# A change to a kernel

A Trainium2 kernel in raw Bass. Each change is traced through the code before it is run; then its result is given, and at the end why.

## The inputs

The reference program's inputs, by name, type and shape:

~~~text
x: float32 [3125, 64]
src: int32 [53125]
dst: int32 [53125]
edge_attr_8: float32 [53125, 8]
L0_gnn_Wq: float32 [64, 64]
L0_gnn_bq: float32 [64]
L0_gnn_Wk: float32 [64, 64]
L0_gnn_bk: float32 [64]
L0_gnn_Wv: float32 [64, 64]
L0_gnn_bv: float32 [64]
L0_gnn_Wo: float32 [64, 64]
L0_gnn_bo: float32 [64]
L1_gnn_W_P_w: float32 [64, 128]
L1_gnn_W_P_b: float32 [128]
L1_gnn_W_pos: float32 [1, 128]
L1_gnn_qT: float32 [2, 128, 128]
L1_gnn_kT: float32 [2, 128, 128]
L1_gnn_vT: float32 [2, 128, 128]
L1_gnn_ln_scale: float32 [2, 128]
L1_gnn_ln_bias: float32 [2, 128]
L1_gnn_inv_w: float32 [128, 64]
L1_gnn_inv_b: float32 [64]
~~~

## The kernel

This version passes the check below. Parts that the changes do not touch are left out, as marked.

~~~python
from contextlib import ExitStack
import concourse.bass as bass
from concourse import mybir
P = 128
N = 3125
E = 53125
D0, H0 = 64, 8
DM, H1 = 128, 4
LAYERS = 2
NB = -(-N // P)
NPAD = NB * P
TG = 4
SLOTS = 4
RING = 10
HI = 32
W0P = 2 + H0
VW0 = D0 + H0
PB = 512 // VW0
BIG = 1.0e38
CB = 4
EC = -(-E // P)
TAIL = E - (EC - 1) * P
EG = 4
# ... lines 24 to 29 stand in the diff
FAR = -1000
EARLY, BESIDE, BETWEEN = 104, 0, 8
PC = EC // 4
C = -(-NB // CB)
OWN = [(c, range(c * CB, min(c * CB + CB, NB))) for c in range(C)]
# ... lines 35 to 41 stand in the diff
    ALU = mybir.AluOpType
    ACT = mybir.ActivationFunctionType
    AX = mybir.AxisListType
    ds = bass.ds
    ctx = ExitStack()
    with ctx:
        def sb(name, shape, dt=f32):
            return ctx.enter_context(nc.sbuf_tensor(name, shape, dt))
        def dram(name, shape, dt=f32):
            return nc.dram_tensor(name, shape, dt, kind="Internal").ap()
        def sem(name):
            return ctx.enter_context(nc.semaphore(name))
        def sems(name, n):
            return [sem(f"{name}{k}") for k in range(n)]
        sorted_d = dram("sorted_d", [P * T, W0P])
        grouped_d = dram("grouped_d", [P * T, 2], i32)
        segT0_d = dram("segT0_d", [T, P], bf16)
        segT1_d = dram("segT1_d", [T, P], bf16)
        kv0_d = dram("kv0_d", [NPAD, 2 * D0])
        kv1_d = [dram(f"kv1_{l}_d", [NPAD, 2 * DM]) for l in range(LAYERS)]
        ident = sb("ident", [P, P])
        ident16 = sb("ident16", [P, P], f16)
        ones_below = sb("ones_below", [P, 2 * P])
        ones, below = ones_below[:, 0:P], ones_below[:, P:2 * P]
        above = sb("above", [P, P])
        after = sb("after", [P, P])
        iota = sb("iota", [P, P])
        iota16 = sb("iota16", [P, P], f16)
        ones16 = sb("ones16", [P, P], f16)
        node = sb("node", [P, 1])
        S0 = sb("S0", [P, T, W0P])
        rows0 = sb("rows0", [P, EC], i32)
        gate0 = sb("gate0", [P, T + 1])
        blk_bc = gate0[:, 0:T]
        seg0 = sb("seg0", [P, T])
        tiles = sb("tiles", [P, T], i32)
        blk0, off0, blk1 = tiles[0:1, :], tiles[32:33, :], tiles[64:65, :]
        span0 = sb("span0", [1, HI], i32)
        pay1 = sb("pay1", [P, EC, 2], i32)
        rows1 = sb("rows1", [P, EC], i32)
        S1 = sb("S1", [P, T, 2], i32)
        seg1 = gate0[:, 0:T]
        arena = sb("arena", [P, T * D0 + 256])
        work = sb("work", [P, 5632])
        def taker(tensor, taken):
            at = [taken]
            def take(*shape, dt=f32):
                size = 1
                for n in shape:
                    size *= n
                words = size if dt in (f32, i32) else -(-size // 2)
                ap = tensor[:, at[0]:at[0] + words]
                at[0] += words
                if dt is not f32:
                    ap = ap.bitcast(dt)[:, 0:size]
                if len(shape) == 2:
                    ap = ap.rearrange("p (a b) -> p a b", a=shape[0])
                if len(shape) == 3:
                    ap = ap.rearrange("p (a b c) -> p a b c", a=shape[0], b=shape[1])
                return ap
            return take
        take = taker(arena, 18944)
        src1, dst1 = take(EC, dt=i32), take(EC, dt=i32)
# ... lines 105 to 117 stand in the diff
        lane_i = take(QUAD * EG, dt=i32)
        cnt, incl, seed = take(P)[0:HI], take(P)[0:HI], take(P)[0:HI]
        look = take(4)[0:HI]
        look16 = take(2, dt=f16)[0:HI]
        per_lane = take(QUAD * EG)
        tiles_i = take(2, dt=i32)[0:HI, 0:1]
        tiles_f, ends0 = (take(1)[0:HI] for _ in range(2))
        ge0 = take(T)[0:HI]
        iota_t = take(T)[0:HI]
        step0 = take(3, T)[32:33]
        attr = work[:, P:P + EC * H0].rearrange("p (a b) -> p a b", a=EC)
        kvst = attr.rearrange("p a b -> p (a b)")[:, 0:NB * 2 * D0].rearrange("p (a b) -> p a b", a=NB)
        take = taker(arena, 0)
        A1 = take(NB, EC, dt=f16)
        M1 = take(NB, PC)
        hs_early = A1.rearrange("p a b -> p (a b)").bitcast(f32)[:, 0:NB * D0].rearrange("p (a b) -> p a b", a=NB)
        sq_early = A1.rearrange("p a b -> p (a b)").bitcast(f32)[:, NB * D0:2 * NB * D0].rearrange("p (a b) -> p a b", a=NB)
        ones1 = take(EC)
        place_f = take(EC)
        blk_i, place1, hi1, lo1 = (take(EC, dt=i32) for _ in range(4))
        blk_f = take(EC, dt=f16)
# ... lines 139 to 144 stand in the diff
        emb = take(NB, DM)
        res = take(NB, DM)
        embT = take(2, CB * P)
        dev = take(2, CB, DM)
        qkv = take(NB, 3 * DM)
        hs, sq = take(NB, D0), take(NB, D0)
        more_kv = [take(TG, 2 * DM) for _ in range(RING - SLOTS)]
        diff = work[:, 0:P]
        take = taker(work, 0)
        RT = take(2, TG * P)
        segb = take(4, BC * P, dt=bf16)
        prod = take(2, TG, DM)
        vw = take(3, TG, DM)
        take = taker(work, 2 * TG * P)
        bwd = take(H0 + 1, T + 2)
        take = taker(work, 2 * TG * P + 4 * BC * P // 2 + 2 * TG * DM)
        vw0 = take(2, TG, VW0)
        xs = sb("xs", [P, NB, D0])
        mean = sb("mean", [P, NB])
        var = sb("var", [P, NB])
        W0 = sb("W0", [D0 + 1, 3 * D0])
        Wo = sb("Wo", [D0 + 1, D0])
        Wp = sb("Wp", [D0 + 2, DM])
        W1 = sb("W1", [P, LAYERS, 3, DM])
        lns = sb("lns", [P, LAYERS])
        lnb = sb("lnb", [P, LAYERS])
        lns_bc = sb("lns_bc", [P, DM])
        lnb_bc = sb("lnb_bc", [P, DM])
        invw = sb("invw", [P, D0])
        invb = sb("invb", [P, D0])
        eps = sb("eps", [P, 1])
        kv = sb("kv", [P, SLOTS, TG, 2 * DM])
        ring = [kv[:, n, :, :] for n in range(SLOTS)] + more_kv
# ... lines 178 to 182 left out
        q0 = chunks[:, 0:NB * D0].rearrange("p (a b) -> p a b", a=NB)
        take = taker(chunks, 0)
        chunk_f, chunk_b = take(H0 + 1, NB), take(H0 + 1, NB)
        meets, whole = take(NB), take(NB)
        meets_h, whole_h = take(H0, NB), take(H0, NB)
        CH = NB * H0 // 2
        carry = take(2, 2, P)[0:CH]
        link = take(2, P)[0:CH]
        lines = work[0:CH, 0:8 * P].rearrange("p (k a e) -> p k a e", k=4, a=2)
        red = sb("red", [P, 2, TG * H0])
        wts = sb("wts", [P, 3, TG, H1])
        rden = sb("rden", [P, NB, H0])
        PS = ctx.enter_context(nc.psum_tensor("PS", [P, 8 * 512], f32))
        banks = [PS[:, n * 512:(n + 1) * 512] for n in range(8)]
        s_turn = sem("s_turn")
        s_const = sem("s_const")
        s_mask = sem("s_mask")
        s_tail = sem("s_tail")
        s_ends = sem("s_ends")
        s_attr = sem("s_attr")
        s_v = sem("s_v")
        s_key = sem("s_key")
        s_oh = sem("s_oh")
        s_ohu = sem("s_ohu")
        s_scan = sem("s_scan")
        s_tiles = sem("s_tiles")
        s_starts = sem("s_starts")
        s_seed = sem("s_seed")
        s_look0 = sem("s_look0")
        s_ge0 = sem("s_ge0")
        s_blk0 = sem("s_blk0")
        s_span = sem("s_span")
# ... lines 215 to 221 stand in the diff
        s_h = sem("s_h")
        s_hs = sem("s_hs")
        s_more = sem("s_more")
        s_row = sem("s_row")
        s_pay = sem("s_pay")
        s_paya = sem("s_paya")
        s_sc0 = sem("s_sc0")
        s_pat = sem("s_pat")
        s_fill = sem("s_fill")
        s_S = sem("s_S")
        s_seg0 = sem("s_seg0")
        s_tot1 = sem("s_tot1")
        s_cnt1 = sem("s_cnt1")
        s_scan1 = sem("s_scan1")
        s_place1 = sem("s_place1")
        s_ge1 = sem("s_ge1")
        s_blk1 = sem("s_blk1")
        s_row1 = sem("s_row1")
        s_sc1 = sem("s_sc1")
        s_x = sem("s_x")
        s_w = sem("s_w")
        s_zero = sem("s_zero")
        s_var = sem("s_var")
        s_std = sem("s_std")
        s_hn = sem("s_hn")
        s_tp = sem("s_tp")
        s_ts = sem("s_ts")
        s_pj = sem("s_pj")
        s_pjs = sem("s_pjs")
        s_tab0 = sem("s_tab0")
        s_t0 = sem("s_t0")
        s_t0s = sem("s_t0s")
# ... lines 254 to 284 left out
        s_en = sem("s_en")
        s_emb = sem("s_emb")
        s_pq = sem("s_pq")
        s_qkv = sem("s_qkv")
        s_tab1 = sem("s_tab1")
        s_clear = sem("s_clear")
        s_dist1 = sem("s_dist1")
        s_R1 = sem("s_R1")
        s_RT1 = sem("s_RT1")
        s_qe1 = sem("s_qe1")
        s_prod1 = sem("s_prod1")
        s_red1 = sem("s_red1")
        s_clip1 = sem("s_clip1")
        s_exp1 = sem("s_exp1")
        s_vw1 = sem("s_vw1")
        s_sum1 = sem("s_sum1")
        s_num = sem("s_num")
        s_var1 = sem("s_var1")
        s_std1 = sem("s_std1")
        s_y = sem("s_y")
        s_yT = sem("s_yT")
        s_fin = sem("s_fin")
        s_add = sem("s_add")
        s_kv0 = sems("s_kv0_", SLOTS)
        s_kv1 = sems("s_kv1_", RING)
        s_segb0 = sems("s_segb0_", 4)
        s_segb1 = sems("s_segb1_", 4)
        vcount = [0]
        def vstep(ins):
            vcount[0] += 1
            ins.then_inc(s_v, 1)
            nc.vector.wait_ge(s_v, vcount[0])
# ... lines 317 to 325 stand in the diff
        BLOCKS0 = banks[7][:, 0:T]
        SPAN = banks[6][0:1, 0:HI]
        COUNTS, BEFORE = banks[7][:, 0:NB], banks[7][:, 32:32 + NB]
        BLOCKS1 = banks[7][:, 0:T]
        def loads_sync(sp):
            most = (EC - 1) * P
            sp.wait_ge(s_tail, 1)
            for to, at in ((src1, src), (dst1, dst)):
                sp.dma_start(to[:, 0:EC - 1], at[0:most].rearrange("(p t) -> p t", p=P)).then_inc(s_ends, 16)
                sp.dma_start(to[0:TAIL, EC - 1:EC], at[most:E].rearrange("(p t) -> p t", t=1)
                             ).then_inc(s_ends, 16)
            load_x(sp)
            sp.dma_start(attr[:, 0:EC - 1, :], edge_attr[0:most].rearrange("(p t) h -> p t h", p=P)
                         ).then_inc(s_attr, 16)
            sp.dma_start(attr[0:TAIL, EC - 1, :], edge_attr[most:E]).then_inc(s_attr, 16)
            load_weights(sp)
            sp.wait_ge(s_pat, 1)
            sp.dma_start(sorted_d.rearrange("(p t) w -> p t w", p=P), S0[:, :, :]).then_inc(s_fill, 16)
            sp.dma_start(grouped_d.rearrange("(p t) w -> p t w", p=P), S1[:, :, :]).then_inc(s_fill, 16)
        def sorted_sync(sp):
            sp.wait_ge(s_sc0, 16 * EC)
            sp.wait_ge(s_tab0, 16 * C)
            sp.dma_start(S0[:, :, :], sorted_d.rearrange("(p t) w -> p t w", p=P)).then_inc(s_S, 16)
        iota_h = iota16[:, 0:HI].unsqueeze(1).to_broadcast([P, EG, HI])
        def onehots(g, b):
            cols = slice(g * EG, g * EG + EG)
            nc.vector.tensor_tensor(A16[:, b, :, :], iota_h, khi[:, cols].unsqueeze(2).to_broadcast([P, EG, HI]),
                                    ALU.is_equal)
            for j in range(EG):
                done = nc.vector.tensor_scalar(B16[:, b, j, :], iota16[:, :], klo[:, g * EG + j:g * EG + j + 1],
                                               None, ALU.is_equal)
            done.then_inc(s_oh, 1)
        def keys_vector(dve):
            dve.wait_ge(s_ends, 64)
            vstep(nc.vector.tensor_scalar(digit_i, dst1, 7, None, ALU.logical_shift_right))
            vstep(nc.vector.tensor_copy(khi, digit_i))
            vstep(nc.vector.tensor_scalar(digit_i, dst1, P - 1, None, ALU.bitwise_and))
            vstep(nc.vector.tensor_copy(klo, digit_i))
            nc.vector.tensor_scalar(keyc, dst1, -2048.0, None, ALU.add).then_inc(s_key, 1)
            dve.wait_ge(s_key, 1)
            dve.wait_ge(s_fill, 32)
            nc.vector.tensor_scalar(S0[:, 0:EC, 0:1], dst1.unsqueeze(2), 1.0, None, ALU.add)
# ... lines 368 to 383 stand in the diff
            nc.vector.tensor_copy(look16[:, 1:2], STARTS)
            vstep(nc.vector.tensor_copy(look[:, 1:2], STARTS))
            nc.vector.tensor_tensor(ends0, look[:, 1:2], tiles_f, ALU.add).then_inc(s_look0, 1)
            dve.wait_ge(s_look0, 1)
# ... lines 388 to 410 stand in the diff
                        group_step(dve, 1 + n // (2 * NB + 1), n % (2 * NB + 1))
                if s == QUAD - 1:
                    rows_vector(dve, q)
        def rows_vector(dve, q):
            more = MORE[q % 2]
            dve.wait_ge(s_first, (q + 1) * QUAD * EG)
            dve.wait_ge(s_more, q + 1)
            vstep(nc.vector.tensor_tensor(place, rank.rearrange("p a b -> p (a b)"),
                                          first.rearrange("p a b -> p (a b)"), ALU.add))
            vstep(nc.vector.reciprocal(per_lane, more[:, :, 0]))
            vstep(nc.vector.scalar_tensor_tensor(ratio, place, 0.5, per_lane, ALU.add, ALU.mult))
            vstep(nc.vector.tensor_copy(lane_i, ratio))
            vstep(nc.vector.tensor_copy(lane, lane_i))
            vstep(nc.vector.tensor_tensor(over, lane, ratio, ALU.is_gt))
            vstep(nc.vector.tensor_tensor(lane, lane, over, ALU.subtract))
            vstep(nc.vector.scalar_tensor_tensor(over, lane, 1.0, more[:, :, 0], ALU.mult, ALU.mult))
            vstep(nc.vector.scalar_tensor_tensor(lane, lane, float(T), over, ALU.mult, ALU.subtract))
            vstep(nc.vector.tensor_tensor(lane, lane, more[:, :, 1], ALU.add))
            nc.vector.tensor_tensor(rows0[:, q * QUAD * EG:(q + 1) * QUAD * EG], lane, place,
                                    ALU.add).then_inc(s_row, 1)
            dve.wait_ge(s_row, q + 1)
        def tables0_vector(dve):
            dve.wait_ge(s_blk0, 1)
            vstep(nc.vector.tensor_scalar(blk_bc, BLOCKS0, float(NB - 1), None, ALU.min))
            nc.vector.tensor_copy(blk0, blk_bc[0:1, :])
            for k in range(3):
                done = nc.vector.tensor_scalar(step0[:, k, :], blk_bc[32:33, :], float(PB * (k + 1)), float(512 - PB * VW0),
                                               ALU.is_ge, ALU.mult)
            vstep(done)
            vstep(nc.vector.tensor_tensor(step0[:, 0, :], step0[:, 0, :], step0[:, 1, :], ALU.add))
            vstep(nc.vector.tensor_tensor(step0[:, 0, :], step0[:, 0, :], step0[:, 2, :], ALU.add))
            vstep(nc.vector.scalar_tensor_tensor(off0, blk_bc[32:33, :], float(VW0), step0[:, 0, :], ALU.mult,
                                                 ALU.add))
# ... lines 444 to 501 stand in the diff
            act.wait_ge(s_attr, 32)
            act.wait_ge(s_fill, 32)
            nc.scalar.copy(S0[:, 0:EC - 1, 2:W0P], attr[:, 0:EC - 1, :])
            nc.scalar.copy(S0[0:TAIL, EC - 1, 2:W0P], attr[0:TAIL, EC - 1, :]).then_inc(s_paya, 1)
            act.wait_ge(s_paya, 1)
# ... lines 507 to 537 stand in the diff
                n = P if c < EC - 1 else TAIL
                gp.indirect_dma_start(
                    out=sorted_d, out_offset=bass.IndirectOffsetOnAxis(ap=rows0[0:n, c:c + 1], axis=0),
                    in_=S0[0:n, c, :], in_offset=None).then_inc(s_sc0, 16)
        def scatter1_gpsimd(gp, columns):
            for t in columns:
                n = P if t < EC - 1 else TAIL
                if t % PC == 0:
                    gp.wait_ge(s_row1, t // PC + 1)
                gp.indirect_dma_start(
                    out=grouped_d, out_offset=bass.IndirectOffsetOnAxis(ap=rows1[0:n, t:t + 1], axis=0),
                    in_=pay1[0:n, t, :], in_offset=None).then_inc(s_sc1, 16)
        def scatters_gpsimd(gp):
            gp.wait_ge(s_fill, 32)
            scatter1_gpsimd(gp, range(EARLY))
            gp.wait_ge(s_pay, 1)
            gp.wait_ge(s_paya, 1)
            at = EARLY
            for q in range(NQ):
                scatter0_gpsimd(gp, q)
                scatter1_gpsimd(gp, range(at, at + BESIDE))
                at += BESIDE
            scatter1_gpsimd(gp, range(at, at + BETWEEN))
        def group_vector(dve):
            vstep(nc.vector.tensor_scalar(blk_i, src1, 7, None, ALU.logical_shift_right))
            vstep(nc.vector.tensor_copy(blk_f, blk_i))
            nc.vector.tensor_scalar(pay1[:, :, 0:1], src1.unsqueeze(2), P - 1, None, ALU.bitwise_and)
            nc.vector.tensor_copy(pay1[:, :, 1:2], dst1.unsqueeze(2))
            nc.vector.memset(ones1, 1.0)
            for b in range(NB):
                done = nc.vector.tensor_scalar(A1[:, b, :], blk_f, float(b), None, ALU.is_equal, ALU.add,
                                               accum_out=tot1[:, b:b + 1])
            done.then_inc(s_tot1, 1)
# ... lines 571 to 574 left out
            vstep(nc.vector.tensor_tensor_scan(end1, ones[:, 0:NB], cnt1, 0.0, ALU.mult, ALU.add))
            vstep(nc.vector.tensor_tensor(base1, end1, cnt1, ALU.subtract))
            vstep(nc.vector.scalar_tensor_tensor(base1, base1, float(P), BEFORE, ALU.mult, ALU.add))
            vstep(nc.vector.tensor_scalar(base1, base1, -1.0, None, ALU.add))
            vstep(nc.vector.scalar_tensor_tensor(sel1, end1[0:NB, :], 1.0, ident[0:NB, 0:NB], ALU.mult,
                                                 ALU.mult, accum_out=endp1))
# ... lines 581 to 585 left out
        def group_step(dve, k, n):
            cols = slice(k * PC, (k + 1) * PC)
            if n < NB:
                if n == 0:
                    since(dve, s_row1, k)
                    if k == 0:
                        dve.wait_ge(s_tot1, 1)
                nc.vector.tensor_tensor_scan(M1[:, n, :], ones1[:, cols], A1[:, n, cols], base1[:, n:n + 1],
                                             ALU.mult, ALU.add).then_inc(s_scan1, 1)
            elif n < 2 * NB:
                b = n - NB
                if b == 0:
                    dve.wait_ge(s_scan1, (k + 1) * NB)
                    vstep(nc.vector.tensor_copy(base1, M1[:, :, PC - 1]))
                nc.vector.tensor_tensor(M1[:, b, :], M1[:, b, :], A1[:, b, cols], ALU.mult).then_inc(s_place1, 1)
            else:
# ... lines 602 to 606 left out
                nc.vector.scalar_tensor_tensor(rows1[:, cols], lo1[:, cols], float(T), hi1[:, cols], ALU.mult,
# ... lines 608 to 620 left out
        def constants_gpsimd(gp):
            kw = dict(allow_small_or_imprecise_dtypes=True)
            nc.gpsimd.memset(src1[:, EC - 1:EC], NPAD)
            nc.gpsimd.memset(dst1[:, EC - 1:EC], NPAD).then_inc(s_tail, 1)
# ... lines 625 to 634 left out
        def constants_vector(dve):
            nc.vector.memset(ones, 1.0)
            nc.vector.memset(ones16[:, :], 1.0)
            nc.vector.memset(zeros16, 0.0)
            dve.wait_ge(s_const, 1)
            nc.vector.tensor_scalar(ident[:, :], diff, 0.0, None, ALU.is_equal)
            nc.vector.tensor_scalar(ident16[:, :], diff, 0.0, None, ALU.is_equal)
            nc.vector.tensor_scalar(below[:, :], diff, 0.0, None, ALU.is_lt)
            nc.vector.tensor_scalar(after[:, :], diff, 1.0, None, ALU.is_equal)
            nc.vector.tensor_scalar(node[:, :], diff[:, 0:1], -1.0, None, ALU.mult)
# ... lines 645 to 675 left out
        def norm_vector(dve, n, dev_h, dev_sq):
# ... lines 677 to 679 left out
            vstep(nc.vector.tensor_scalar(mean[:, :], mean[:, :], 1.0 / D0, None, ALU.mult))
            vstep(nc.vector.tensor_tensor(dev_h, xs[:, :, :],
                                          mean[:, :].unsqueeze(2).to_broadcast([P, NB, D0]), ALU.subtract))
            vstep(nc.vector.tensor_tensor(dev_sq, dev_h, dev_h, ALU.mult))
            vstep(nc.vector.tensor_reduce(var[:, :], dev_sq, AX.X, ALU.add))
            nc.vector.tensor_scalar(var[:, :], var[:, :], 1.0 / D0, 1e-5, ALU.mult, ALU.add).then_inc(s_var, 1)
            dve.wait_ge(s_std, n + 1)
            vstep(nc.vector.reciprocal(var[:, :], var[:, :]))
            vstep(nc.vector.tensor_tensor(dev_h, dev_h,
                                          var[:, :].unsqueeze(2).to_broadcast([P, NB, D0]), ALU.mult))
# ... lines 690 to 693 left out
        def turned_scalar(act, n):
            for c, own in OWN:
                act.wait_ge(s_tp, n * C + c + 1)
                nc.scalar.copy(hT[0:D0, c * CB * P:(own[-1] + 1) * P],
                               banks[c][0:D0, 0:len(own) * P]).then_inc(s_ts, 1)
        def turned_tensor(pe, n, rows_h):
            pe.wait_ge(s_hn, n + 1)
            for c, own in OWN:
                for b in own:
                    done = nc.tensor.transpose(banks[c][0:D0, (b % CB) * P:(b % CB + 1) * P], rows_h[:, b, :],
                                               ident[:, :])
                done.then_inc(s_tp, 1)
            pe.wait_ge(s_ts, (n + 1) * C)
        def project0_tensor(pe):
            pe.wait_ge(s_w, wcount[0])
            for b in range(NB):
                since(pe, s_pjs, b - 3)
                nc.tensor.matmul(banks[b % 4][:, 0:3 * D0], hT[0:D0 + 1, b * P:(b + 1) * P], W0[:, :], start=True,
                                 stop=True).then_inc(s_pj, 1)
        def project0_scalar(act):
            for b in range(NB):
                act.wait_ge(s_pj, b + 1)
                nc.scalar.copy(q0[:, b, :], banks[b % 4][:, 0:D0])
                nc.scalar.copy(kvst[:, b, :], banks[b % 4][:, D0:3 * D0]).then_inc(s_pjs, 1)
# ... lines 718 to 722 left out
        def gather0_gpsimd(gp):
            gp.wait_ge(s_tab0, 16 * C)
            gp.wait_ge(s_S, 16)
            for g in range(NG):
                since(gp, s_prod0, g - SLOTS + 1)
                since(gp, s_vc, g - SLOTS + 1)
# ... lines 729 to 734 left out
        def seg0_vector(dve):
# ... lines 736 to 742 left out
            nc.vector.tensor_scalar(gate0[:, 1:T], gate0[:, 1:T], 2 * BIG, -BIG, ALU.mult, ALU.add).then_inc(s_gate, 1)
            dve.wait_ge(s_t0, 1)
            nc.vector.tensor_copy(segT, banks[7][0:T // 4, :].rearrange("p (a e) -> p a e", a=4)).then_inc(s_t0s, 1)
        def seg_tensor(pe, seg, ready, turned):
            pe.wait_ge(ready, 1)
            n = T // 4
            for a in range(4):
                done = nc.tensor.transpose(banks[7][0:n, a * P:(a + 1) * P], seg[:, a * n:(a + 1) * n],
                                           ident[:, :])
# ... lines 752 to 756 left out
        def spread0_sync(sp):
            for u in range(T // BC):
                since(sp, s_RT0, (u - 3) * (BC // TG))
                sp.dma_start(segb[:, u % 4, :], segT0_d[u * BC:(u + 1) * BC, :].rearrange("t e -> (t e)")
                             .partition_broadcast(P)).then_inc(s_segb0[u % 4], 16)
        def a_vector(dve):
            def one_hot_t(g):
                u = g // (BC // TG)
                dve.wait_ge(s_segb0[u % 4], 16 * (u // 4 + 1))
                since(dve, s_qe0, g - 1)
                at = (g % (BC // TG)) * TG * P
                nc.vector.tensor_scalar(RT[:, g % 2, :], segb[:, u % 4, at:at + TG * P], node[:, 0:1], None,
# ... lines 769 to 772 left out
            for g in range(NG):
# ... lines 774 to 777 left out
                since(dve, s_red0, g - 1)
                nc.vector.tensor_tensor(prod[:, g % 2, :, 0:D0], kv[:, g % SLOTS, :, 0:D0],
                                        banks[g % 2][:, 0:TG * D0].rearrange("p (j c) -> p j c", j=TG),
                                        ALU.mult).then_inc(s_prod0, 1)
                dve.wait_ge(s_prod0, g + 1)
                since(dve, s_lg0, g - 1)
# ... lines 784 to 787 left out
                at = S0[:, g * TG:(g + 1) * TG, 2:W0P]
                nc.vector.scalar_tensor_tensor(
                    at, red[:, g % 2, :].rearrange("p (j h) -> p j h", j=TG), (D0 // H0) ** -0.5, at,
                    ALU.mult, ALU.add).then_inc(s_lg0, 1)
        def load_tensor(table, g, most):
            _, got = nc.values_load_multi_w_load_instructions(
                table[:, g * TG:(g + 1) * TG], min_val=0, max_val=most, engines=[mybir.EngineType.PE])
            return got
        def a_tensor(pe):
            table = q0[:, :, :].rearrange("p b c -> p (b c)")
            for g in range(NG):
                blocks = load_tensor(blk0, g, NB - 1)
                pe.wait_ge(s_RT0, g + 1)
                since(pe, s_prod0, g - 1)
                for j in range(TG):
                    done = nc.tensor.matmul(banks[g % 2][:, j * D0:(j + 1) * D0], RT[:, g % 2, j * P:(j + 1) * P],
                                            table[:, ds(blocks[j] * D0, D0)], start=True, stop=True)
                done.then_inc(s_qe0, 1)
        def a_scalar(act):
            for g in range(NG):
                act.wait_ge(s_kv0[g % SLOTS], 16 * TG * (g // SLOTS + 1))
                nc.scalar.copy(values[:, g * TG:(g + 1) * TG, :], kv[:, g % SLOTS, :, D0:2 * D0]).then_inc(s_vc, 1)
# ... lines 810 to 822 left out
        def max_vector(dve):
# ... lines 824 to 841 left out
            vstep(nc.vector.tensor_scalar(whole, whole, 2 * BIG, -BIG, ALU.mult, ALU.add))
# ... lines 843 to 845 left out
            vstep(nc.vector.tensor_scalar(meets, meets, 2 * BIG, -BIG, ALU.mult, ALU.add))
# ... lines 847 to 867 left out
            for b in range(NB):
                at = fwd[:, 0:H0, ds(places0[b] + 1, 1)]
                vstep(nc.vector.tensor_tensor(at, at, into[:, 0, :, b:b + 1], ALU.max))
                at = bwd[:, 0:H0, ds(places0[b + 1], 1)]
                vstep(nc.vector.tensor_tensor(at, at, into[:, 1, :, b:b + 1], ALU.max))
# ... lines 873 to 876 left out
        def max_tensor(pe):
# ... lines 878 to 880 left out
            def turn(bank, pair):
                for n, rows_h in enumerate(pair):
                    flat = rows_h[:, 0:H0, :].rearrange("p h b -> p (h b)")
                    for k in range(2):
                        done = nc.tensor.transpose(bank[0:CH, (n * 2 + k) * P:(n * 2 + k + 1) * P],
                                                   flat[:, k * CH:(k + 1) * CH], ident[:, :])
# ... lines 887 to 891 left out
            for k in range(2):
                for a in range(2):
                    done = nc.tensor.transpose(banks[5][:, (k * 2 + a) * CH:(k * 2 + a + 1) * CH], carry[:, k, a, :],
                                               ident[0:CH, 0:CH])
            done.then_inc(s_carries, 1)
        def max_scalar(act):
            for n in range(2):
                act.wait_ge(s_turn, n + 1)
                nc.scalar.copy(lines[:, 2 * n:2 * n + 2, :, :],
# ... lines 901 to 903 left out
            at = S0[:, :, 2:W0P]
            nc.scalar.activation(at, at, ACT.Exp).then_inc(s_ex, 1)
            act.wait_ge(s_ex, 1)
        def b_vector(dve):
            dve.wait_ge(s_ex, 1)
            for g in range(NG):
                since(dve, s_sum0, g - SLOTS + 1)
# ... lines 911 to 915 left out
                since(dve, s_sum0, g - 1)
                nc.vector.tensor_tensor(
# ... lines 918 to 920 left out
                    ALU.mult).then_inc(s_vw0, 1)
        def b_scalar(act):
            for g in range(NG):
                since(act, s_sum0, g - 1)
                nc.scalar.copy(vw0[:, g % 2, :, D0:VW0], S0[:, g * TG:(g + 1) * TG, 2:W0P]).then_inc(s_wb, 1)
        def b_tensor(pe):
            pe.wait_ge(s_clear0, 1)
            for g in range(NG):
# ... lines 929 to 932 left out
                for j in range(TG):
                    done = nc.tensor.matmul(PS[:, ds(places[j], VW0)], R[:, g % SLOTS, j, :], vw0[:, g % 2, j, :],
                                            start=False, stop=True, skip_group_check=True)
# ... lines 936 to 938 left out
        def out0_vector(dve):
# ... lines 940 to 946 left out
            for sums, lo, hi in PARTS:
                done = nc.vector.tensor_tensor(
                    hs[:, lo:hi, :].rearrange("p b (h d) -> p b h d", h=H0),
                    sums[:, :, 0:D0].rearrange("p b (h d) -> p b h d", h=H0),
                    rden[:, lo:hi, :].unsqueeze(3).to_broadcast([P, hi - lo, H0, D0 // H0]), ALU.mult)
# ... lines 952 to 969 left out
        def seg1_sync(sp):
            sp.wait_ge(s_sc1, 16 * EC)
# ... lines 972 to 989 left out
        def embed_tensor(pe):
            for c, own in OWN:
                w = len(own) * P
                lo = c * CB * P
                since(pe, s_eTs, c - 1)
                nc.tensor.matmul(banks[c % 2][:, 0:w], Wp[:, :], hT[:, lo:lo + w], start=True,
                                 stop=True).then_inc(s_eT, 1)
                since(pe, s_en, c - 1)
# ... lines 998 to 1002 left out
        def project1_tensor(pe, l, c, own):
            pe.wait_ge(s_eTs, l * C + c + 1)
            for b in own:
                n = l * NB + b
                since(pe, s_qkv, n - 1)
# ... lines 1008 to 1011 left out
        def project1_scalar(act, l, c, own):
            for b in own:
                n = l * NB + b
                act.wait_ge(s_pq, n + 1)
                nc.scalar.copy(qkv[:, b, :], banks[6 + n % 2][:, 0:3 * DM]).then_inc(s_qkv, 1)
        def embed_scalar(act):
            for c, own in OWN:
# ... lines 1019 to 1022 left out
                nc.scalar.copy(embT[:, c % 2, 0:w], banks[c % 2][:, 0:w]).then_inc(s_eTs, 1)
# ... lines 1024 to 1039 left out
        def gather1_gpsimd(gp, l):
# ... lines 1041 to 1043 left out
            for g in range(NG):
                n = l * NG + g
                s = n % RING
                since(gp, s_vw1, n - RING + 1)
# ... lines 1048 to 1052 left out
        def c_vector(dve, l):
            def one_hot_t(g):
# ... lines 1055 to 1058 left out
                since(dve, s_qe1, n - 1)
                at = (g % (BC // TG)) * TG * P
                nc.vector.tensor_scalar(RT[:, g % 2, :], segb[:, (n // (BC // TG)) % 4, at:at + TG * P],
                                        node[:, 0:1], None, ALU.is_equal).then_inc(s_RT1, 1)
            def logits(g):
# ... lines 1064 to 1067 left out
                nc.vector.tensor_tensor(prod[:, g % 2, :, :], ring[s][:, :, 0:DM],
                                        banks[7].rearrange("p (j c) -> p j c", j=TG),
                                        ALU.mult).then_inc(s_prod1, 1)
                dve.wait_ge(s_prod1, n + 1)
                since(dve, s_exp1, n - 1)
# ... lines 1073 to 1078 left out
            def weigh(g):
# ... lines 1080 to 1082 left out
                since(dve, s_sum1, n - 2)
                nc.vector.tensor_tensor(
# ... lines 1085 to 1087 left out
                    ALU.mult).then_inc(s_vw1, 1)
# ... lines 1089 to 1096 left out
        def c_scalar(act, l):
            def one_hot(g):
                n = l * NG + g
                s = n % SLOTS
                since(act, s_sum1, n - SLOTS + 1)
# ... lines 1102 to 1112 left out
            for g in range(NG):
# ... lines 1114 to 1117 left out
                since(act, s_sum1, n - 2)
                nc.scalar.activation(wts[:, n % 3, :, :].rearrange("p j h -> p (j h)"),
                                     red[:, g % 2, 0:TG * H1], ACT.Exp).then_inc(s_exp1, 1)
        def c_tensor(pe, l):
# ... lines 1122 to 1126 left out
            def expand(g):
                n = l * NG + g
                pe.wait_ge(s_RT1, n + 1)
                since(pe, s_prod1, n)
                table = qkv.rearrange("p b c -> p (b c)")
                for j in range(TG):
                    done = nc.tensor.matmul(banks[7][:, j * DM:(j + 1) * DM], RT[:, g % 2, j * P:(j + 1) * P],
                                            table[:, ds(blocks[g % 3][j] * (3 * DM), DM)], start=True, stop=True)
                done.then_inc(s_qe1, 1)
            def sums(g):
# ... lines 1137 to 1140 left out
                for j in range(TG):
                    nc.tensor.matmul(PS[:, ds(blocks[g % 3][j] * DM, DM)], R[:, s, j, :], vw[:, n % 3, j, :],
                                     start=False, stop=True, skip_group_check=True)
                    done = nc.tensor.matmul(PS[:, ds(blocks[g % 3][j] * H1 + NB * DM, H1)], R[:, s, j, :],
                                            wts[:, n % 3, j, :], start=False, stop=True, skip_group_check=True)
# ... lines 1146 to 1155 left out
        def post_vector(dve, l):
            last = l == LAYERS - 1
            def residual(i, c, own):
                lo, hi = own[0], own[-1] + 1
                nc.vector.tensor_tensor(
# ... lines 1161 to 1163 left out
                    ALU.mult).then_inc(s_num, 1)
# ... lines 1165 to 1167 left out
                vstep(nc.vector.tensor_scalar(mean[:, lo:hi], mean[:, lo:hi], 1.0 / DM, None, ALU.mult))
# ... lines 1169 to 1171 left out
                vstep(nc.vector.tensor_tensor(dev[:, i % 2, 0:hi - lo, :], res[:, lo:hi, :], res[:, lo:hi, :],
                                              ALU.mult))
                nc.vector.tensor_reduce(var[:, lo:hi], dev[:, i % 2, 0:hi - lo, :], AX.X,
                                        ALU.add).then_inc(s_var1, 1)
            def norm(i, c, own):
# ... lines 1177 to 1179 left out
                nc.vector.tensor_tensor(res[:, lo:hi, :], res[:, lo:hi, :],
                                        var[:, lo:hi].unsqueeze(2).to_broadcast([P, hi - lo, DM]),
                                        ALU.mult).then_inc(s_y, 1)
# ... lines 1183 to 1195 left out
            if not last:
                for c, own in OWN:
# ... lines 1198 to 1200 left out
                    vstep(nc.vector.tensor_tensor(emb[:, lo:hi, :], res[:, lo:hi, :],
                                                  lns_bc[:, :].unsqueeze(1).to_broadcast(to), ALU.mult))
                    vstep(nc.vector.tensor_tensor(emb[:, lo:hi, :], emb[:, lo:hi, :],
                                                  lnb_bc[:, :].unsqueeze(1).to_broadcast(to), ALU.add))
        def post_scalar(act, l):
# ... lines 1206 to 1210 left out
            def features(i, c, own):
# ... lines 1212 to 1221 left out
                if l < LAYERS - 1:
                    before = sum(len(FIRST[m][1]) for m in range(i))
                    for m, b in enumerate(own):
                        n = (l + 1) * NB + before + m
                        act.wait_ge(s_pq, n + 1)
                        nc.scalar.copy(qkv[:, b, :], banks[6 + n % 2][:, 0:3 * DM]).then_inc(s_qkv, 1)
# ... lines 1228 to 1232 left out
        def post_tensor(pe, l):
            for i, (c, own) in enumerate(FIRST):
                pe.wait_ge(s_y, l * C + i + 1)
                pe.wait_ge(s_num, l * C + i + 1)
                for b in own:
                    done = nc.tensor.transpose(banks[c][:, (b % CB) * P:(b % CB + 1) * P], res[:, b, :],
                                               ident[:, :])
                done.then_inc(s_yT, 1)
                pe.wait_ge(s_eTs, (l + 1) * C + i + 1)
                if l < LAYERS - 1:
                    before = sum(len(FIRST[m][1]) for m in range(i))
                    for m, b in enumerate(own):
                        n = (l + 1) * NB + before + m
                        since(pe, s_qkv, n - 1)
# ... lines 1247 to 1250 left out
                else:
                    since(pe, s_add, i - 1)
# ... lines 1253 to 1281 left out
        def _(gp):
# ... lines 1283 to 1285 left out
            scatter1_gpsimd(gp, range(EARLY + NQ * BESIDE + BETWEEN, EC))
# ... lines 1287 to 1372 left out
~~~

## The check

Each version is built for the chip and then run in the instruction-level simulator with its race detector on. The run must end, and the outputs must be finite and agree with the reference within bounds. A version can fail by a data race, a semaphore race, a deadlock, NaN or inf, wrong values, a read of memory that it has not written, or a refusal by the build. The simulator fills memory that was never written with NaN and refuses most reads of bytes that still belong to an earlier tile.

## Change 1, to the kernel above

~~~diff
--- before.py
+++ after.py
@@ -24,6 +24,9 @@
 NEG = EC // EG
 QUAD = 4
 NQ = NEG // QUAD
+ONES = 16
+AHEAD = 4
+TABLES = 3
 T = 440
 NG = T // TG
 BC = 8
@@ -35,7 +38,7 @@
 FIRST = [OWN[C - 1]] + OWN[:C - 1]
 assert NB % CB == 1 and N % P and EC % (EG * QUAD) == 0 and NPAD - N < P
 assert T * P + P > E + NB * (P - 1) and T % BC == 0 and BC % TG == 0
-assert EC % 4 == 0 and EARLY <= PC and EARLY + NQ * BESIDE + BETWEEN < EC
+assert EC % 4 == 0 and NEG % AHEAD == 0 and ONES % AHEAD == 0 and EARLY <= PC and EARLY + NQ * BESIDE + BETWEEN < EC
 def build(nc, x, src, dst, edge_attr, wq, bq, wk, bk, wv, bv, wo, bo, wp, wpb, wpos, qT, kT, vT,
           ln_scale, ln_bias, inv_w, inv_b, out):
     f32, i32, f16, bf16 = mybir.dt.float32, mybir.dt.int32, mybir.dt.float16, mybir.dt.bfloat16
@@ -105,13 +108,9 @@
         digit_i = take(EC, dt=i32)
         khi = take(EC, dt=f16)
         klo, keyc = take(EC), take(EC)
-        A16 = take(2, EG, HI, dt=f16)
-        B16 = take(2, EG, P, dt=f16)
-        AT = take(2, EG, P)[0:HI]
-        AT16 = take(2, EG, P, dt=f16)[0:HI]
-        diag = take(2 * EG, P, dt=f16)
+        diag = take(4 * EG, P, dt=f16)
         zeros16 = take(P, dt=f16)
-        Hs = take(2, P)[0:HI]
+        Hs = take(4, P)[0:HI]
         scr, scr2 = take(2, 2 * P), take(2, P)
         rank, first = take(QUAD, EG), take(QUAD, EG)
         place, ratio, lane, over = (take(QUAD * EG) for _ in range(4))
@@ -139,6 +138,10 @@
         tot1, cnt1, end1, base1, ge1 = take(NB), take(NB), take(NB), take(NB), take(T)[0:NB]
         cnt1_i = take(NB, dt=i32)
         sel1, endp1 = take(NB)[0:NB], take(2)[0:NB, 0:1]
+        A16 = take(ONES, EG * HI, dt=f16).rearrange("p g (j e) -> p g j e", j=EG)
+        B16 = take(ONES, EG * P, dt=f16).rearrange("p g (j e) -> p g j e", j=EG)
+        AT = take(3, EG, P)[0:HI]
+        AT16 = take(3, EG, P, dt=f16)[0:HI]
         values = arena[:, 0:T * D0].rearrange("p (t c) -> p t c", c=D0)
         segT = arena[:, T * D0:T * D0 + 256].bitcast(bf16).rearrange("p (a e) -> p a e", a=4)[0:T // 4]
         take = taker(arena, 0)
@@ -215,7 +218,6 @@
         s_at = sem("s_at")
         s_ats = sem("s_ats")
         s_diag = sem("s_diag")
-        s_bc = sem("s_bc")
         s_rank = sem("s_rank")
         s_look = sem("s_look")
         s_first = sem("s_first")
@@ -317,9 +319,9 @@
         def since(eng, semaphore, value):
             if value > 0:
                 eng.wait_ge(semaphore, value)
-        H = banks[0][0:HI, 0:P]
-        KEYS = [banks[2 + n][:, 0:2 * P] for n in range(2)]
-        LOOK = [banks[4 + n][:, 0:2 * P] for n in range(2)]
+        H = [banks[n][0:HI, 0:P] for n in (0, 5)]
+        KEYS = [banks[2 + n][:, 0:2 * P] for n in range(TABLES)]
+        LOOK = [banks[2 + n][:, 2 * P:4 * P] for n in range(TABLES)]
         ATP = banks[6].bitcast(f16)[0:HI, 0:EG * P].rearrange("p (j e) -> p j e", j=EG)
         MORE = [banks[n][:, 0:QUAD * EG * 2].rearrange("p (c k) -> p c k", k=2) for n in (1, 7)]
         STARTS = banks[7][0:HI, 0:1]
@@ -368,16 +370,18 @@
             nc.vector.tensor_copy(S0[:, 0:EC, 1:2].bitcast(i32), src1.unsqueeze(2)).then_inc(s_pay, 1)
         def sort_vector(dve):
             for g in range(NEG):
-                since(dve, s_ohu, g - 1)
-                onehots(g, g % 2)
-            dve.wait_ge(s_ohu, NEG)
-            vstep(nc.vector.tensor_copy(cnt, H))
+                if g % AHEAD == 0:
+                    since(dve, s_ohu, (g - ONES) // AHEAD + 1)
+                onehots(g, g % ONES)
+            dve.wait_ge(s_ohu, NEG // AHEAD)
+            vstep(nc.vector.tensor_copy(cnt, H[0]))
             vstep(nc.vector.tensor_tensor_scan(incl, ones[0:HI, :], cnt, 0.0, ALU.mult, ALU.add))
             nc.vector.tensor_tensor(seed, incl, cnt, ALU.subtract).then_inc(s_seed, 1)
             vstep(nc.vector.tensor_scalar(tiles_i, incl[:, P - 1:P], float(P - 1), None, ALU.add))
             vstep(nc.vector.tensor_scalar(tiles_i, tiles_i, 7, None, ALU.logical_shift_right))
             nc.vector.tensor_copy(tiles_f, tiles_i).then_inc(s_tiles, 1)
-            onehots(0, 0)
+            for g in range(2):
+                onehots(g, g)
             dve.wait_ge(s_tiles, 1)
             nc.vector.tensor_scalar(look16[:, 0:1], tiles_f, 1.0, None, ALU.max)
             dve.wait_ge(s_starts, 1)
@@ -388,23 +392,22 @@
             nc.vector.tensor_scalar(ge0, iota_t, ends0, None, ALU.is_ge).then_inc(s_ge0, 1)
             tables0_vector(dve)
             for g in range(NEG):
-                b, q, s = g % 2, g // QUAD, g % QUAD
-                if g + 1 < NEG:
-                    dve.wait_ge(s_h, g * (EG // 2) + 1)
-                    since(dve, s_first, g * EG)
-                    onehots(g + 1, 1 - b)
+                b, q, s = g % ONES, g // QUAD, g % QUAD
+                if g + 2 < NEG:
+                    since(dve, s_look, (g + 3 - ONES) * (EG // 2))
+                    since(dve, s_first, (g + 3 - ONES) * EG)
+                    onehots(g + 2, (g + 2) % ONES)
                 for j in range(EG):
                     c = g * EG + j
                     u, k = c // 2, c % 2
                     since(dve, s_first, c - 1)
-                    dve.wait_ge(s_bc, u + 1)
+                    dve.wait_ge(s_look, u + 1)
                     nc.vector.scalar_tensor_tensor(
-                        scr[:, k, 0:(k + 1) * P], KEYS[u % 2][:, 0:(k + 1) * P], keyc[:, c:c + 1],
+                        scr[:, k, 0:(k + 1) * P], KEYS[u % TABLES][:, 0:(k + 1) * P], keyc[:, c:c + 1],
                         ones_below[:, (1 - k) * P:2 * P], ALU.is_equal, ALU.mult,
                         accum_out=rank[:, s, j:j + 1]).then_inc(s_rank, 1)
-                    dve.wait_ge(s_look, u + 1)
                     nc.vector.scalar_tensor_tensor(
-                        scr2[:, k, :], LOOK[u % 2][:, k * P:(k + 1) * P], 1.0, B16[:, b, j, :], ALU.mult, ALU.mult,
+                        scr2[:, k, :], LOOK[u % TABLES][:, k * P:(k + 1) * P], 1.0, B16[:, b, j, :], ALU.mult, ALU.mult,
                         accum_out=first[:, s, j:j + 1]).then_inc(s_first, 1)
                     if 0 <= c - QUAD * EG < 3 * (2 * NB + 1):
                         n = c - QUAD * EG
@@ -444,58 +447,69 @@
             nc.vector.tensor_copy(span0[:, :], SPAN).then_inc(s_span, 1)
             vstep(nc.vector.tensor_scalar(blk_bc, blk_bc, float(P), 1.0, ALU.mult, ALU.add))
         def sort_tensor(pe):
-            nc.tensor.matmul(H, zeros16[:, 0:HI], zeros16, start=True, stop=True, skip_group_check=True)
-            def count(b, j):
-                return nc.tensor.matmul(H, A16[:, b, j, :], B16[:, b, j, :], start=False,
+            nc.tensor.matmul(H[0], zeros16[:, 0:HI], zeros16, start=True, stop=True, skip_group_check=True)
+            nc.tensor.matmul(H[1], zeros16[:, 0:HI], zeros16, start=True, stop=True, skip_group_check=True)
+            def count(n, b, j):
+                return nc.tensor.matmul(H[n], A16[:, b, j, :], B16[:, b, j, :], start=False,
                                         stop=True, skip_group_check=True)
+            def count_pair(n, u):
+                c = 2 * u
+                count(n, (c // EG) % ONES, c % EG)
+                return count(n, (c // EG) % ONES, c % EG + 1)
             for g in range(NEG):
                 pe.wait_ge(s_oh, g + 1)
                 for j in range(EG):
-                    done = count(g % 2, j)
-                done.then_inc(s_ohu, 1)
+                    done = count(0, g % ONES, j)
+                if g % AHEAD == AHEAD - 1:
+                    done.then_inc(s_ohu, 1)
             pe.wait_ge(s_seed, 1)
-            nc.tensor.matmul(H, ident[0:HI, 0:HI], seed, start=True, stop=True,
-                             skip_group_check=True).then_inc(s_h, 1)
+            for n in range(2):
+                done = nc.tensor.matmul(H[n], ident[0:HI, 0:HI], seed, start=True, stop=True, skip_group_check=True)
+            done.then_inc(s_h, 1)
             pe.wait_ge(s_tiles, 1)
             nc.tensor.matmul(STARTS, above[0:HI, 0:HI], tiles_f, start=True, stop=True).then_inc(s_starts, 1)
-            def transposes(g, b):
+            def transposes(g):
                 pe.wait_ge(s_oh, NEG + g + 1)
                 since(pe, s_ats, g)
                 for j in range(EG):
-                    done = nc.tensor.transpose(ATP[:, j, :], A16[:, b, j, :], ident16[:, :])
+                    done = nc.tensor.transpose(ATP[:, j, :], A16[:, g % ONES, j, :], ident16[:, :])
                 done.then_inc(s_at, 1)
             pe.wait_ge(s_look0, 1)
             nc.tensor.matmul(SPAN, look[:, 1:2], ident[0:HI, 0:HI], start=True, stop=True)
             pe.wait_ge(s_ge0, 1)
             nc.tensor.matmul(BLOCKS0, ones[0:HI, :], ge0, start=True, stop=True).then_inc(s_blk0, 1)
             pe.wait_ge(s_span, 1)
-            transposes(0, 0)
+            transposes(0)
+            count_pair(1, 0).then_inc(s_h, 1)
+            transposes(1)
             for g in range(NEG):
-                b, q, s = g % 2, g // QUAD, g % QUAD
+                q, s = g // QUAD, g % QUAD
                 pe.wait_ge(s_ats, g + 1)
                 if s == 0:
                     since(pe, s_row, q - 1)
                 for k in range(EG // 2):
                     u = g * (EG // 2) + k
-                    n = u % 2
+                    n = u % TABLES
                     pe.wait_ge(s_hs, u + 1)
-                    count(b, 2 * k)
-                    count(b, 2 * k + 1).then_inc(s_h, 1)
+                    done = count_pair(u % 2, u)
+                    if u + 1 < EC // 2:
+                        done = count_pair(u % 2, u + 1)
+                    done.then_inc(s_h, 1)
                     pe.wait_ge(s_diag, 2 * u + 2)
-                    since(pe, s_rank, 2 * u - 2)
-                    at = (2 * u) % (2 * EG)
+                    since(pe, s_rank, 2 * (u - TABLES) + 2)
+                    since(pe, s_first, 2 * (u - TABLES) + 2)
+                    at = (2 * u) % (4 * EG)
                     nc.tensor.matmul(KEYS[n], ones16[:, :], diag[:, at:at + 2, :].rearrange("p a e -> p (a e)"),
-                                     start=True, stop=True).then_inc(s_bc, 1)
-                    since(pe, s_first, 2 * u - 2)
+                                     start=True, stop=True)
                     for j in range(2):
-                        done = nc.tensor.matmul(LOOK[n][:, j * P:(j + 1) * P], AT[:, b, 2 * k + j, :], Hs[:, n, :],
-                                                start=True, stop=True)
+                        done = nc.tensor.matmul(LOOK[n][:, j * P:(j + 1) * P], AT[:, g % 3, 2 * k + j, :],
+                                                Hs[:, u % 4, :], start=True, stop=True)
                     done.then_inc(s_look, 1)
                     for j in range(2 * k, 2 * k + 2):
-                        more = nc.tensor.matmul(MORE[q % 2][:, s * EG + j, :], AT16[:, b, j, :], look16[:, 0:2],
+                        more = nc.tensor.matmul(MORE[q % 2][:, s * EG + j, :], AT16[:, g % 3, j, :], look16[:, 0:2],
                                                 start=True, stop=True)
-                    if g + 1 < NEG and k == 0:
-                        transposes(g + 1, 1 - b)
+                    if g + 2 < NEG and k == 0:
+                        transposes(g + 2)
                 if s == QUAD - 1:
                     more.then_inc(s_more, 1)
         def payload_scalar(act):
@@ -507,31 +521,33 @@
         def sort_scalar(act):
             act.wait_ge(s_key, 1)
             def diagonal(c):
-                nc.scalar.activation(diag[:, c % (2 * EG), :], ident16[:, :], ACT.Copy,
+                nc.scalar.activation(diag[:, c % (4 * EG), :], ident16[:, :], ACT.Copy,
                                      scale=keyc[:, c:c + 1]).then_inc(s_diag, 1)
-            def transposed(g, b):
+            def transposed(g):
                 act.wait_ge(s_at, g + 1)
-                nc.scalar.copy(AT16[:, b, :, :], ATP)
-                nc.scalar.copy(AT[:, b, :, :], ATP).then_inc(s_ats, 1)
-            def table(n, slot):
-                act.wait_ge(s_h, n)
-                nc.scalar.copy(Hs[:, slot, :], H).then_inc(s_hs, 1)
-            for c in range(EG):
+                nc.scalar.copy(AT16[:, g % 3, :, :], ATP)
+                nc.scalar.copy(AT[:, g % 3, :, :], ATP).then_inc(s_ats, 1)
+            def table(u):
+                act.wait_ge(s_h, u + 1)
+                since(act, s_look, u - 3)
+                nc.scalar.copy(Hs[:, u % 4, :], H[u % 2]).then_inc(s_hs, 1)
+            for c in range(2 * EG):
                 diagonal(c)
-            table(1, 0)
-            transposed(0, 0)
+            table(0)
+            transposed(0)
+            table(1)
+            transposed(1)
             for g in range(NEG):
                 for k in range(EG // 2):
                     u = g * (EG // 2) + k
-                    if u + 1 < EC // 2:
-                        since(act, s_look, u)
-                        table(u + 2, (u + 1) % 2)
-                    if g + 1 < NEG:
-                        since(act, s_bc, u - 1)
-                        diagonal(2 * u + EG)
-                        diagonal(2 * u + EG + 1)
-                if g + 1 < NEG:
-                    transposed(g + 1, 1 - g % 2)
+                    if u + 2 < EC // 2:
+                        table(u + 2)
+                    if g + 2 < NEG:
+                        since(act, s_look, u - 3)
+                        diagonal(2 * u + 2 * EG)
+                        diagonal(2 * u + 2 * EG + 1)
+                if g + 2 < NEG:
+                    transposed(g + 2)
         def scatter0_gpsimd(gp, q):
             gp.wait_ge(s_row, q + 1)
             for c in range(q * QUAD * EG, (q + 1) * QUAD * EG):
~~~

### Trace

1. The hunks in order.
 - Constants ONES=16, AHEAD=4, TABLES=3, and an extended assert.
 - Arena from 18944: A16, B16, AT and AT16 leave; `diag` becomes 16 slots and `Hs` 4.
 - Arena from 0: A16 and B16 return with 16 slots, AT and AT16 with 3, placed after `endp1`.
 - `s_bc` removed.
 - PSUM: H is in banks 0 and 5; KEYS is the low half of banks 2, 3, 4 and LOOK the high half.
 - sort_vector: waits on s_ohu, s_look and s_first; one-hots run two groups ahead.
 - sort_tensor: two H accumulators, count_pair, transposes two groups ahead.
 - sort_scalar: tables and diagonals run further ahead.

2. Constants. EC = 416, NEG = 104, NQ = 26, NB = 25, PC = 104, EC//2 = 208 pairs. 104 % 4 = 0 and 16 % 4 = 0, so the assert holds.

3. Space. Does the low region reach 18944, where src1 begins? A1 25·416/2 = 5200, M1 2600, ones1 and place_f 832, four int arrays 1664, blk_f 208: 10504. The tot1 row is 100 + 440, cnt1_i 25, sel1 and endp1 27: 11096. A16 is 16·128/2 = 1024, B16 16·512/2 = 4096, AT 1536, AT16 768: 18520. That is 424 words below 18944. In the upper region 2176 words leave and 512 + 256 arrive, so it shrinks. The two-dimensional `take` followed by `rearrange("p g (j e) -> p g j e")` gives [P,16,4,32] and [P,16,4,128], as the uses index them.

4. Who else uses words 11096 to 18520 during the sort? group_vector and group_step stay in A1, M1 and the small arrays below; hs_early and sq_early end at 3200. `values` covers it later, but is written after s_kv0, from gather0, which waits s_S; s_S needs s_sc0 at 16·EC, hence every s_row, hence the last s_more. By then the last PE use and the last DVE read of B16 are done. The calling order after line 1287 is left out.

5. Counting pass. `since(dve, s_ohu, (g - ONES) // AHEAD + 1)`: g=16 waits 1, which PE gives after group 3, and the DVE then fills slots 0 to 3. g=100 waits 22, groups up to 87, whose slots 4 to 7 are taken by 100 to 103. PE increments at g=3, 7, …, 103: 26, equal to `NEG // AHEAD`. `onehots(g, g)` for 0 and 1 come after that wait, so the old slots are free.

6. The tables. Does Hs for pair u hold seed plus pairs below u? Both H[n] get the seed with start=True; s_h=1 sits on the second matmul. table(0) reads H[0] = seed. `count_pair(1, 0)` makes H[1] = seed + pair 0, s_h=2, table(1). At loop u=0 PE waits s_hs≥1, adds pairs 0 and 1 to H[0], s_h=3; table(2) reads that. At u=1 H[1] gains pairs 1 and 2. At u=100, H[0] already holds pairs below 100 and gains 100 and 101, for table 102. At u=207 only pair 207 is added; tables stop at 207, since `u + 2 < EC // 2` ends at u=205. The values agree.

7. Is H written while ACT copies it? PE touches H[u%2] at u only after s_hs≥u+1, that very copy. Meanwhile the other bank may be read, and it is a different bank. `cnt` reads H[0] before s_seed, and PE waits s_seed before reseeding. In banks 0 and 5 no other start=True falls in the loop, so the written-bits survive.

8. Are the one-hots ready for count_pair(u+1)? For odd u it reaches group g+1. transposes(g+1) ran at iteration g-1 (or in the prologue, for group 1) and waited s_oh ≥ NEG+g+2. Covered.

9. One-hot slot reuse. At DVE g=14, onehots(16) overwrites slot 0 of group 0. It waits s_look≥2 and s_first≥4. s_look 2 follows count_pair(1) at u=1 on PE; group 0 is pairs 0 and 1, and both uses of pair 1 (u=0 and u=1) precede it. TensorE matmuls complete in program order, as the Trainium skill's TensorE page states. s_first 4 covers the DVE's own reads of B16 slot 0. At g=101, onehots(103) waits s_look≥176, pairs to 175, so group 87 is done. Good.

10. KEYS without s_bc. The DVE waits s_look≥u+1, carried by the second LOOK matmul, after KEYS in PE order; so KEYS is complete too. Bank reuse: at u=3 PE waits s_rank≥2 and s_first≥2, the DVE's reads of pair 0 in bank 2. KEYS and LOOK of one pair share a bank, so does the DVE read KEYS while PE writes LOOK there? No: the DVE's first read comes after both LOOK matmuls, and PE returns only three pairs later. start=True of LOOK clears bits of the bank, not data, as the PSUM page says, and nothing accumulates there.

11. diag: slots c%16. diagonal(2u+8) overwrites column 2u-8, pair u-4; the wait is s_look≥u-3, i.e. pair u-4 finished. PE needs s_diag≥2u+2; eight come first, then two per u, up to g=101: 8 + 2·204 = 416. Hs: table(u) overwrites pair u-4 under s_look≥u-3. Both exact.

12. AT and AT16, three slots. transposed(g+2) writes the slot of g-1. It waits s_at≥g+3, incremented by transposes(g+2) at iteration g, k=0, which stands after every LOOK and MORE matmul of g-1. ATP in bank 6: transposes(g+2) waits s_ats≥g+2, so transposed(g+1) has copied. SPAN in bank 6 is read before `pe.wait_ge(s_span, 1)` lets go.

13. Deadlock, prologue. ACT: table(0), transposed(0), table(1), transposed(1). PE: seed s_h=1, transposes(0), s_h=2, transposes(1), which waits s_ats≥1. The DVE issues onehots 0 and 1 before its own s_tiles and s_starts waits, so s_oh reaches 106 without PE. The chain starts-look0-ge0-blk0-span alternates in the old order.

14. Deadlock, loop. At PE iteration g, k=0, transposes(g+2) needs s_oh ≥ NEG+g+3, from onehots(g+2) at the head of DVE iteration g, before that iteration's s_look wait. To get there the DVE finishes g-1, needing s_look≥2g, already issued. At a quad's end rows_vector(q) waits s_more q+1, set at the end of PE g=4q+3; PE there needs only onehots(4q+5), issued at the head of DVE iteration 4q+3. It also needs s_ats≥g+2: ACT transposed(g+1) follows table(2g+1), whose s_h≥2g+2 comes from PE u=2g-1. At u the PE waits s_rank of pair u-3, which the DVE can reach. No cycle.

15. MORE alternates banks 1 and 7 under the unchanged s_row wait. Each semaphore touched has a single incrementing engine, and the counts are monotone. Operands keep their types: f16 one-hots, fp32 AT with Hs, f16 AT16 with look16; KEYS is 256 columns in one bank.

16. Weighing: no fault is met on the printed lines. The riskiest access is the PE adding two pairs to one H bank while ACT copies tables ahead, closed by `pe.wait_ge(s_hs, u + 1)`; next is the dropped s_bc, closed by `dve.wait_ge(s_look, u + 1)`. What remains is the unseen call order around the moved arena buffers. The forecast is a pass.

Verdict before the run: it passes the check (chance of passing: 88 in 100).

### Result

The version passed the check. It also gave the right result on a Trainium2 chip.

## Why change 1 passed

A near version failed with a data race:

~~~text
PsumBankConflict: PSUM bank conflict (core 0): PE WRITE(PS) and the earlier Activation READ(PS) both use PSUM bank 0, partitions 0-31, and nothing orders them: the earlier instruction is Activation instruction #11 and engine PE is only synchronized with Activation instructions through #0.
Prior Instruction I-18207 : ACT TensorCopy wait:S[s_h]>=1 out=[dt.float32@arena_set+22320:[[28416, 32], [1, 128]]] in=[dt.float32@PS_set:[[4096, 32], [1, 128]]]  update:S[s_hs]++1
[cut]
~~~

From that version to this one (the hunks that bear on the fault; 8 others are left out):

~~~diff
--- before.py
+++ after.py
@@ -320,9 +320,8 @@
             if value > 0:
                 eng.wait_ge(semaphore, value)
-        H = [banks[0][0:HI, n * P:(n + 1) * P] for n in range(2)]
-        KEYS = [banks[2 + n // 2][:, (n % 2) * 2 * P:(n % 2 + 1) * 2 * P] for n in range(AHEAD)]
-        LOOK = [banks[4 + n // 2][:, (n % 2) * 2 * P:(n % 2 + 1) * 2 * P] for n in range(AHEAD)]
-        ATP = [banks[6].bitcast(f16)[0:HI, n * EG * P:(n + 1) * EG * P].rearrange("p (j e) -> p j e", j=EG)
-               for n in range(2)]
+        H = [banks[n][0:HI, 0:P] for n in (0, 5)]
+        KEYS = [banks[2 + n][:, 0:2 * P] for n in range(TABLES)]
+        LOOK = [banks[2 + n][:, 2 * P:4 * P] for n in range(TABLES)]
+        ATP = banks[6].bitcast(f16)[0:HI, 0:EG * P].rearrange("p (j e) -> p j e", j=EG)
         MORE = [banks[n][:, 0:QUAD * EG * 2].rearrange("p (c k) -> p c k", k=2) for n in (1, 7)]
         STARTS = banks[7][0:HI, 0:1]
~~~

The weakest place is the second running table. In the prologue `count_pair(1, 0).then_inc(s_h, 1)` writes H[1] with no wait on `s_hs`, while `table(0)` may still copy H[0]. In the loop `pe.wait_ge(s_hs, u + 1)` orders only the copy of the same table; the copy for u+1 can overlap PE's write. What keeps this right is `H = [banks[n][0:HI, 0:P] for n in (0, 5)]`.

The near version had both tables in `banks[0]`, at `n * P`. Its message names an Activation read with `wait:S[s_h]>=1`, which is `table(0)`, and a PE write in bank 0, partitions 0-31, with nothing between. The write is likely the prologue count into H[1]; the printed part does not name it.

The rule, from the PSUM page (the message names the bank and partitions, not the write's columns): two engines on one bank and quadrant need an order even when their columns are disjoint.

The same rework gave each KEYS/LOOK pair one bank, read by DVE only after `s_look`, and left a single ATP guarded by `since(pe, s_ats, g)`. The near version had shared banks there too; its waits there are not printed, and its message shows no fault there. The kernel before the change had one H, and PE waited `s_hs` before each later count.

The trace in hindsight. The forecast was right. Step 7 decided it, with "it is a different bank", though it did not pair the prologue count with `table(0)`.

Step 16 is false in "closed by `pe.wait_ge(s_hs, u + 1)`": that wait orders the same table only; banks 0 and 5 separate the other.

Step 13 is false in "so s_oh reaches 106 without PE": group 16 waits `s_ohu` 1, so without PE's counting increments it stops at 16. The chain still has no cycle, since PE's n-th counting increment needs only `s_oh` 4n, which the DVE has reached before it waits for that increment.

Recounted and sound: 11096, 18520, 424 words, 26 increments, 416 diagonals, 176. Step 4 rested on call order left out; the result settles that doubt.

To carry over. When one PSUM accumulator becomes two so that one engine can write ahead while another copies, check that the two lie in different banks or different quadrants, or that a wait orders each write against the copy of the other one, the prologue write included.
